# A change to a kernel

A Trainium2 kernel in raw Bass. Each change is traced through the code before it is run; then its result is given, and at the end why.

## The inputs

From the reference program:

~~~python
kernel_name = 'mk_prb_d1_jaxref_r4_a749c7'
~~~

The reference program's inputs, by name, type and shape:

~~~text
L0_attn_x: float32 [8, 512, 256]
L0_attn_Wq: float32 [256, 1024]
L0_attn_Wk: float32 [256, 1024]
L0_attn_Wv: float32 [256, 1024]
L0_attn_proj: float32 [64, 64]
L0_attn_Wo: float32 [1024, 256]
L0_attn_bo: float32 [256]
L0_ffn_g1: float32 [256]
L0_ffn_g2: float32 [256]
L0_ffn_wq: float32 [256, 256]
L0_ffn_wk: float32 [256, 64]
L0_ffn_wv: float32 [256, 64]
L0_ffn_wo: float32 [256, 256]
L0_ffn_gate: float32 [256, 4]
L0_ffn_w1: float32 [4, 256, 768]
L0_ffn_w2: float32 [4, 768, 256]
L0_ffn_w3: float32 [4, 256, 768]
~~~

## The kernel

This version passes the check below. Parts that the changes do not touch are left out, as marked.

~~~python
from contextlib import ExitStack
import concourse.bass as bass
from concourse import mybir
F32 = mybir.dt.float32
F32R = mybir.dt.float32r
BF16 = mybir.dt.bfloat16
ALU = mybir.AluOpType
ACT = mybir.ActivationFunctionType
AX = mybir.AxisListType.X
P = 128
B, S, D = 8, 512, 256
NJ = S // P
KT = D // P
LN_EPS = 1e-5
RMS_EPS = 1.1920928955078125e-07
LIN_EPS = 1e-6
NH, NKV, HD = 16, 4, 16
NU = NH // 2
NQ = NH // 4
PARTS_Q = ((0, 0), (16, 1), (48, 0))
PARTS_K = ((0, 0), (16, 0), (48, 1))
SHIFT_ROW = 32
P_OFF = (0, 512, 1024, 896)
LH, LD = 16, 64
INNER = LH * LD
NP_ = LH // 2
PW = 2 * LD + 1
CT = 32
NE, HID = 4, 768
NM = HID // P
class Steps:
    def __init__(self, sem, per):
        self.sem, self.per, self.b, self.k = sem, per, 0, 0
    def start(self, b):
        self.b, self.k = b, 0
    def link(self, eng, ins):
        self.k += 1
        assert self.k <= self.per, "more steps than counted"
        ins.then_inc(self.sem, 1)
        eng.wait_ge(self.sem, self.b * self.per + self.k)
    def end(self):
        assert self.k == self.per, (self.k, self.per)
def first(b):
    return isinstance(b, int) and b == 0
def mm3(nc, out, lh, ll, rh, rl, start, stop):
    nc.tensor.matmul(out, lh, rh, start=start, stop=False)
    nc.tensor.matmul(out, lh, rl, start=False, stop=False)
    return nc.tensor.matmul(out, ll, rh, start=False, stop=stop)
def softmax_attention(nc, x, g1, wq, wk, wv, wo, ident_d, mask_d, cos_d, sin_d, qk_d, y2_d, y2_stored, ident, load_ahead, zero_ahead):
# ... lines 50 to 52 left out
    with ExitStack() as ctx:
        def sb(name, shape, dt=F32):
            return ctx.enter_context(nc.sbuf_tensor(name, shape, dt))
        def sem(name):
            return ctx.enter_context(nc.semaphore(name))
# ... lines 58 to 63 left out
        WQ, WK, WV = 2 * D, 4 * 64, NKV * HD
# ... lines 65 to 95 left out
        ps = ctx.enter_context(nc.psum_tensor("ps", [P, 8, 512], F32))
        FRONT, MAXB, EXPB, PVB, TAILB = 0, 1, 4, 6, 7
# ... lines 98 to 134 left out
        NF, NM_, NX, NT = 9, 6 * NU, 5 * NU, 4
        STACKS = 1 + 2 * 3 + 2 * 3
        MUNITS = [(3, (0,)), (3, (1,)), (2, (0,)), (2, (1,)), (1, (0, 1)), (0, (0, 1))]
        XUNITS = [[(0, 0)], [(0, 1), (0, 3)], [(1, 0)], [(1, 1), (1, 3)], [(0, 2), (1, 2)]]
        T_ORDER = (2, 0, 1)
        STATS_AT, VALUES_AT, EXP_FROM = (0, 1, 3), 5, 8
        LAST_QUAD_AT = (0, 1, 2, 4)
        TAIL_AT = [6, 7, 9, 10, 12, 13, 15, 16]
        PV_PIECES = ((0,), (1,), (2, 3))
        def order(f, m, e, t):
            E = [("exp", u, k) for u in range(NU) for k in range(5)] if e is not None else []
# ... lines 146 to 148 left out
            def quad(n, last=""):
                return [("pv" + last, n, k) for k in range(len(PV_PIECES))] + [("ot" + last, n, 0)]
# ... lines 151 to 158 left out
            for i in range(NM_):
                if f is not None and i in STATS_AT:
                    out.append(("stats", 0, STATS_AT.index(i)))
                if m is not None:
                    out.append(("max", i // 6, i % 6))
                if t is not None and e is not None and i in LAST_QUAD_AT:
                    out.append(quad(NQ - 1, "_last")[LAST_QUAD_AT.index(i)])
                if m is not None and i == VALUES_AT:
                    out.append(("values", 0, 0))
                if t is not None and i in TAIL_AT:
                    out.append(("tail", *divmod(TAIL_AT.index(i), 2)))
                if f is not None and i in rows_at:
                    out.append(("rows", 0, rows_at.index(i)))
                if i >= (EXP_FROM if m is not None else 3):
                    exp()
                if f is not None and i in front_at:
                    out.append(("front", *divmod(front_at.index(i), 2)))
                elif ready:
                    out.append(ready.pop(0))
# ... lines 178 to 189 left out
        def quad_batch(what, e, t, par):
            return (t, par) if what.endswith("_last") else (e, 1 - par)
        def front_bank(e, n):
            return ps[:, FRONT if e is not None or n % 2 == 0 else EXPB, :]
        def exp_banks(m):
            return (EXPB, EXPB + 1) if m is not None else (EXPB, EXPB + 1, MAXB, MAXB + 1, MAXB + 2)
# ... lines 196 to 353 left out
        def act_part(act, f, m, e, t, par):
            for what, n, k in order(f, m, e, t):
                if what == "front" and n < KT and k:
                    act.wait_ge(front_psum, NF * f + n + 1)
                    nc.scalar.copy(xrT[0][:, n, :], front_bank(e, n)).then_inc(front_hi, 1)
                elif what == "exp":
                    i = 5 * n + k
                    act.wait_ge(exp_psum, NX * e + i + 1)
                    q = n // 2
                    if n % 2 == 0 and k == 0 and not (first(e) and q < 2):
                        act.wait_ge(pv_done, NQ * e + q - 1)
                    s, banks = 2 * (n % 2), exp_banks(m)
                    bank = ps[:, banks[i % len(banks)], :]
                    if k < 4:
                        h, kt = XUNITS[k][0]
                        o, w = prob[:, q % 2, s + h, P_OFF[kt]:P_OFF[kt] + 512], bank
                    else:
                        o = prob[:, q % 2, s:s + 2, P_OFF[2]:P_OFF[2] + 256]
                        w = bank.rearrange("p (a q) -> p a q", a=2)
                    nc.scalar.activation(o, w, ACT.Exp, scale=HD ** -0.5).then_inc(exp_done, 1)
                elif what in ("pv", "pv_last") and k == len(PV_PIECES) - 1:
                    b, _ = quad_batch(what, e, t, par)
                    act.wait_ge(pv_done, NQ * b + n + 1)
                    if not (first(b) and n < 2):
                        act.wait_ge(ot_psum, NQ * b + n - 1)
                    nc.scalar.copy(oT[:, n % 2, :], ps[:, PVB, :]).then_inc(pv_evac, 1)
                elif what == "tail" and n < KT and k:
                    act.wait_ge(tail_psum, NT * t + n + 1)
                    nc.scalar.copy(o2T[0][:, n, :], ps[:, TAILB, :]).then_inc(tail_hi, 1)
# ... lines 383 to 472 left out
        def zero_stacks(i):
            nc.gpsimd.memset(qs[i][:].bitcast(F32), 0.0)
            nc.gpsimd.memset(kp[i][:].bitcast(F32), 0.0).then_inc(zeros_ready, 1)
# ... lines 476 to 489 left out
            def halves(ap):
                return ap.rearrange("p k (h c) -> p k h c", c=HD)
# ... lines 492 to 546 left out
        def program(eng, part):
            part(eng, 0, None, None, None, 1)
            part(eng, 1, 0, None, None, 0)
            part(eng, 2, 1, 0, None, 1)
            part(eng, 3, 2, 1, 0, 0)
            with eng.Fori(1, B // 2 - 1) as i:
                m = 2 * i + 1
                part(eng, m + 1, m, m - 1, m - 2, 1)
                part(eng, m + 2, m + 1, m, m - 1, 0)
            part(eng, None, B - 1, B - 2, B - 3, 1)
            part(eng, None, None, B - 1, B - 2, 0)
            part(eng, None, None, None, B - 1, 1)
        block = ctx.enter_context(nc.Block())
        @block.sync
        def _(sp):
            sp.dma_start(ident[:], ident_d).then_inc(ident_loaded, 16)
            sp.dma_start(mask, mask_d).then_inc(ident_loaded, 16)
            sp.dma_start(g1c[:], g1.rearrange("(k p) -> p k", p=P), allow_slow_non_contiguous=True).then_inc(consts_loaded, 16)
            sp.dma_start(raw[:, :, 0:D], wq.rearrange("(k p) n -> p k n", p=P)).then_inc(weights_loaded, 16)
            sp.dma_start(raw[:, :, D:D + WV], wk.rearrange("(k p) n -> p k n", p=P)).then_inc(weights_loaded, 16)
            sp.dma_start(raw[:, :, D + WV:D + 2 * WV], wv.rearrange("(k p) n -> p k n", p=P)).then_inc(weights_loaded, 16)
            sp.dma_start(on2[:, 0:KT, :], wo.rearrange("(k p) n -> p k n", p=P)).then_inc(weights_loaded, 16)
            sp.dma_start(cos[:], cos_d).then_inc(consts_loaded, 16)
            sp.dma_start(sin[:], sin_d).then_inc(consts_loaded, 16)
            load_ahead(sp)
            program(sp, sync_part)
        @block.tensor
        def _(pe):
            pe.wait_ge(ident_loaded, 16 * 2)
            nc.tensor.transpose(ps[:, TAILB, 0:P], mask, ident[:]).then_inc(mask_turned, 1)
            program(pe, pe_part)
        @block.scalar
        def _(act):
            program(act, act_part)
        @block.gpsimd
        def _(pool):
            pool_prep.link(pool, nc.gpsimd.memset(mhalf[:], -0.5))
            pool.dma_start(x_sb[:], x_v[0]).then_inc(x_loaded, 16)
            program(pool, pool_part)
        @block.vector
        def _(dve):
            zero_ahead()
            program(dve, dve_part)
def linear_attention(nc, x, wk, wv, wo, bo, sel_d, y2_d, z_d, r1_d, ident, pblk, qs, ahead_loaded,
                     y2_stored, z_stored, r1_stored):
    def tiles(ap):
        return ap.rearrange("b (j p) d -> b p j d", p=P)
    x_v, y2_v, z_v, r1_v = map(tiles, (x, y2_d, z_d, r1_d))
    with ExitStack() as ctx:
        def sb(name, shape, dt=F32):
            return ctx.enter_context(nc.sbuf_tensor(name, shape, dt))
        def sem(name):
            return ctx.enter_context(nc.semaphore(name))
        bob = sb("bob", [P, D])
        mhalf = sb("mhalf2", [P, NJ])
        WQ, WK, WV = ([sb(f"{n}{i}", [P, KT, INNER], F32R) for i in range(2)] for n in ("WQ", "WK", "WV"))
        WO = [sb(f"WO{i}", [P, NP_, D], F32R) for i in range(2)]
        xn = sb("xn", [P, NJ, D])
        st = sb("st2", [P, NJ, 6])
        pad = sb("pad2", [P, 1])
        mv = sb("mv2", [P, NJ, 2])
        vin = sb("vin2", [P, NJ])
        inv = sb("inv2", [P, NJ])
        xb = sb("xb", [P, NJ, D])
        r1 = sb("r1", [P, NJ, D])
        xnT = [sb(f"xnT{i}", [P, KT, S], F32R) for i in range(2)]
        kf = sb("kf", [P, NJ, INNER])
        va = sb("va", [P, NJ, NP_, PW])
        epsb = sb("epsb", [P, 1])
        hm = sb("hm", [P, NP_, CT])
        SEL = sb("SEL", [P, NP_, P], F32R)
        lowm = sb("lowm", [P, 1])
        KV = [sb(f"KV{i}", [P, NP_, P], F32R) for i in range(2)]
        KW = [sb(f"KW{i}", [P, NP_, D], F32R) for i in range(2)]
        kss = sb("kss", [P, NP_, CT])
        qf = sb("qf", [P, NP_, S])
        rdT = sb("rdT", [P, S], F32R)
        NQR = 4
        kvf = qs[:, 0:2, :].rearrange("p a (q c) -> p (a q) c", c=P)
        rd, rh = qs[:, 3, :], qs[:, 2, :].bitcast(F32R)
        QS = [sb(f"QS{i}", [P, NP_, S], F32R) for i in range(2)]
        ps = ctx.enter_context(nc.psum_tensor("ps2", [P, 8, 512], F32))
        RING, KVB, DENB, DB, YB = 0, 2, 4, 5, 7
        NUM = [(KVB + i // 3, (i % 3) * PW) for i in range(NP_)]
        wk_loaded = sem("wk_loaded")
        wv_loaded = sem("wv_loaded")
        wo_loaded = sem("wo_loaded")
        turned = sem("w_turned")
        turned_copied = sem("w_turned_copied")
        folded = sem("w_folded")
        hi_made = sem("w_hi_made")
        wv_hi_made = sem("wv_hi_made")
        wo_split = sem("wo_split")
        sel_made = sem("sel_made")
        wo_hi_made = sem("wo_hi_made")
        lo_made = sem("w_lo_made")
        pool_lo_made = sem("w_pool_lo_made")
        zeros_ready = sem("zeros2_ready")
        mhalf_ready = sem("mhalf2_ready")
        sel_loaded = sem("sel_loaded")
        bob_loaded = sem("bob_loaded")
        ones_ready = sem("ones2_ready")
        x_loaded = sem("x2_loaded")
        y2_loaded = sem("y2_loaded")
        xb_loaded = sem("xb_loaded")
        stats_ready = sem("stats2_ready")
        roots_ready = sem("roots2_ready")
        ln_steps = Steps(sem("ln2_step"), 2)
        xn_ready = sem("xn_ready")
        r1_ready = sem("r1_ready")
        xb_ready = sem("xb_ready")
        ring_psum = sem("ring_psum")
        t_hi = sem("t_hi")
        ring_evac_dve = sem("ring_evac_dve")
        ring_evac_act = sem("ring_evac_act")
        kv_psum = sem("kv_psum")
        kv_evac = sem("kv_evac")
        kvt_psum = sem("kvt_psum")
        kv_hi = sem("kv_hi")
        kv_lo = sem("kv_lo")
        kss_ready = sem("kss_ready")
        den_psum = sem("den_psum")
        den_evac = sem("den_evac")
        rd_ready = sem("rd_ready")
        rd_hi = sem("rd_hi")
        rdt_ready = sem("rdt_ready")
        spread_psum = sem("spread_psum")
        qs_ready = sem("qs_ready")
        qs_hi = sem("qs_hi")
        qs_lo = sem("qs_lo")
        kw_psum = sem("kw_psum")
        kw_hi = sem("kw_hi")
        kw_lo = sem("kw_lo")
        y_psum = sem("y_psum")
        y_evac = sem("y_evac")
        NR = 16 + NP_ + KT
        NRD, NRA = 8 + NP_ + KT, 8
        SPREAD_AFTER = range(4, 4 + NP_)
        OUT_AFTER = range(13, 16)
        NKW = NP_ // 2
        def ring_free(eng, base, u):
            u -= 2
            if u < 0:
                eng.wait_ge(ring_evac_dve, NRD * base + KT + u + 1)
            elif u < 16 and u % 4 >= 2:
                eng.wait_ge(ring_evac_act, NRA * base + 2 * (u // 4) + u % 4 - 1)
            elif u < 16:
                eng.wait_ge(ring_evac_dve, NRD * base + KT + 2 * (u // 4) + u % 4 + 1)
            else:
                eng.wait_ge(ring_evac_dve, NRD * base + KT + 8 + (u - 16) + 1)
        def pe_turn(pe, n):
            for kt in range(KT):
                if not first(n):
                    ring_free(pe, n - 1, NR - KT + kt)
                if kt == 0:
                    pe.wait_ge(xn_ready, NJ * n + NJ)
                for j in range(NJ):
                    last = nc.tensor.transpose(ps[:, RING + kt, j * P:(j + 1) * P], xn[:, j, kt * P:(kt + 1) * P], ident[:])
                last.then_inc(ring_psum, 1)
        def pe_out(pe, e, j):
            if j == 0:
                pe.wait_ge(qs_lo, NP_ * (e + 1))
                pe.wait_ge(kw_lo, NKW * (e + 1))
            elif j == 2:
                pe.wait_ge(y_evac, 2 * e + 1)
            for p in range(NP_):
                l = [QS[i][:, p, j * P:(j + 1) * P] for i in range(2)]
                last = mm3(nc, ps[:, YB, (j % 2) * D:(j % 2 + 1) * D], *l, KW[0][:, p, :], KW[1][:, p, :],
                           p == 0, p == NP_ - 1)
            last.then_inc(y_psum, 1)
        def pe_spread(pe, e, p):
            if p == 0:
                pe.wait_ge(rdt_ready, e + 1)
            if p < 2:
                pe.wait_ge(kw_lo, NKW * (e + 1) - 1 + p)
            else:
                pe.wait_ge(qs_ready, NP_ * e + p - 1)
            nc.tensor.matmul(ps[:, DB + p % 2, :], SEL[:, p, :], rdT[:], start=True, stop=True).then_inc(spread_psum, 1)
        def pe_part(pe, b, n):
            pe.wait_ge(ring_evac_dve, NRD * b + KT)
            for u in range(16):
                j, w, half = u // 4, (WK, WK, WV, WV)[u % 4], u % 2
                ring_free(pe, b, u)
                for kt in range(KT):
                    l = [xnT[i][:, kt, j * P:(j + 1) * P] for i in range(2)]
                    r = [w[i][:, kt, half * 512:(half + 1) * 512] for i in range(2)]
                    last = mm3(nc, ps[:, RING + u % 2, :], *l, *r, kt == 0, kt == KT - 1)
                last.then_inc(ring_psum, 1)
                if first(b):
                    continue
                if u in SPREAD_AFTER:
                    pe_spread(pe, b - 1, SPREAD_AFTER.index(u))
                elif u in OUT_AFTER:
                    pe_out(pe, b - 1, OUT_AFTER.index(u))
            def query(p):
                ring_free(pe, b, 16 + p)
                for kt in range(KT):
                    l = [WQ[i][:, kt, p * P:(p + 1) * P] for i in range(2)]
                    last = mm3(nc, ps[:, RING + p % 2, :], *l, xnT[0][:, kt, :], xnT[1][:, kt, :], kt == 0, kt == KT - 1)
                last.then_inc(ring_psum, 1)
            def kw(i):
                if first(b) and i == 0:
                    pe.wait_ge(wo_split, 1)
                    pe.wait_ge(sel_made, 1)
                if i == 0:
                    pe.wait_ge(kv_lo, 2 * (b + 1))
                if i >= 2:
                    pe.wait_ge(kw_lo, NKW * b + i - 1)
                elif not first(b):
                    pe.wait_ge(qs_ready, NP_ * b - 1 + i)
                for a in range(2):
                    p = 2 * i + a
                    last = mm3(nc, ps[:, DB + i % 2, a * D:(a + 1) * D], KV[0][:, p, :], KV[1][:, p, :],
                               WO[0][:, p, :], WO[1][:, p, :], True, True)
                last.then_inc(kw_psum, 1)
            query(0)
            query(1)
            if not first(b):
                pe_out(pe, b - 1, NJ - 1)
            pe.wait_ge(ring_evac_dve, NRD * b + KT + 8)
            pe.wait_ge(ring_evac_act, NRA * (b + 1))
            for p in range(NP_):
                bank, at = NUM[p]
                for j in range(NJ):
                    last = nc.tensor.matmul(ps[:, bank, at:at + PW], kf[:, j, p * P:(p + 1) * P], va[:, j, p, :],
                                            start=(j == 0), stop=(j == NJ - 1))
            last.then_inc(kv_psum, 1)
            query(2)
            query(3)
            pe.wait_ge(kv_evac, b + 1)
            pe.wait_ge(kss_ready, b + 1)
            for p in range(NP_):
                last = nc.tensor.transpose(ps[:, KVB + p // 4, (p % 4) * P:(p % 4 + 1) * P], kvf[:, p, :], ident[:])
            last.then_inc(kvt_psum, 1)
            for p in range(4, NP_):
                query(p)
            kw(0)
            if n is not None:
                pe_turn(pe, n)
            kw(1)
            pe.wait_ge(ring_evac_dve, NRD * b + KT + 8 + NP_)
            for g in range(2):
                for c in range(4):
                    p = 4 * g + c
                    last = nc.tensor.matmul(ps[CT * c:CT * c + CT, DENB, :], kss[:, p, :], qf[:, p, :],
                                            start=(g == 0), stop=(g == 1), tile_position=(0, CT * c))
            last.then_inc(den_psum, 1)
            for i in range(2, NKW):
                kw(i)
        def pe_finish(pe, e):
            for p in range(NP_):
                pe_spread(pe, e, p)
            for j in range(NJ):
                pe_out(pe, e, j)
        def act_turn(act, n):
            for kt in range(KT):
                act.wait_ge(ring_psum, NR * n + kt + 1)
                nc.scalar.copy(xnT[0][:, kt, :], ps[:, RING + kt, :]).then_inc(t_hi, 1)
        def act_high(act, e, p):
            act.wait_ge(qs_ready, NP_ * e + p + 1)
            nc.scalar.copy(QS[0][:, p, :], qs[:, p % NQR, :]).then_inc(qs_hi, 1)
        HIGH_BEFORE = ((), (), (0, 1), (2,), (3, 4, 5), (6,), (7,), ())
        def act_part(act, b, n):
            if not first(b):
                act.wait_ge(kv_psum, b)
            for j in range(NJ):
                for h in range(2):
                    if not first(b):
                        for p in HIGH_BEFORE[2 * j + h]:
                            act_high(act, b - 1, p)
                    act.wait_ge(ring_psum, NR * b + KT + 4 * j + 2 + h + 1)
                    nc.scalar.copy(va[:, j, 4 * h:4 * h + 4, 0:P],
                                   ps[:, RING + h, :].rearrange("p (q c) -> p q c", c=P)).then_inc(ring_evac_act, 1)
                if j == 0 and not first(b):
                    act_rd(act, b - 1)
            act.wait_ge(kv_psum, b + 1)
            for bank in range(3):
                m = min(3, NP_ - 3 * bank)
                last = nc.scalar.copy(kvf[:, 3 * bank:3 * bank + m, :],
                                      ps[:, KVB + bank, 0:m * PW].rearrange("p (q c) -> p q c", c=PW)[:, :, 0:P])
            last.then_inc(kv_evac, 1)
            act.wait_ge(kvt_psum, b + 1)
            for a in range(2):
                nc.scalar.copy(diagonal(KV[0], a), diagonal(kvt, a)).then_inc(kv_hi, 1)
            for i in range(NKW):
                if i == 1 and n is not None:
                    act_turn(act, n)
                if i == 2:
                    act.wait_ge(den_psum, b + 1)
                    nc.scalar.activation(rd, ps[:, DENB, :], ACT.Identity, bias=epsb[:]).then_inc(den_evac, 1)
                act.wait_ge(kw_psum, NKW * b + i + 1)
                nc.scalar.copy(KW[0][:, 2 * i:2 * i + 2, :], ps[:, DB + i % 2, :].rearrange("p (a d) -> p a d", a=2)
                               ).then_inc(kw_hi, 1)
        def act_finish(act, e):
            act_rd(act, e)
            for p in range(NP_):
                act_high(act, e, p)
        def act_rd(act, e):
            act.wait_ge(rd_ready, e + 1)
            nc.scalar.copy(rh, rd).then_inc(rd_hi, 1)
        wq_raw = qs[:].rearrange("p a n -> p (a n)").rearrange("p (k n) -> p k n", k=KT)
        wo_raw = kf[:, 2:4, :].rearrange("p a n -> p (a n)").rearrange("p (k n) -> p k n", k=NP_)
        va_k = va[:, 0:2, :, :].rearrange("p j q c -> p (j q c)")[:, 0:KT * INNER].rearrange("p (k n) -> p k n", k=KT)
        kvt = ps[:, KVB:KVB + 2, :].rearrange("p b (q c) -> p (b q) c", c=P)
        def diagonal(t, a):
            return t[64 * a:64 * a + 64, :, LD * a:LD * a + LD]
        def dve_stats(dve, n):
            ln_steps.start(n)
            dve.wait_ge(x_loaded, 16 * (n + 1))
            for j in range(NJ):
                last = nc.vector.bn_stats(st[:, j, :], xn[:, j, :])
            ln_steps.link(dve, last)
            nc.vector.memset(pad[:], 0.0)
            for j in range(NJ):
                last = nc.vector.bn_aggr(mv[:, j, :], st[:, j, :])
            ln_steps.link(dve, last)
            nc.vector.tensor_scalar(vin[:], mv[:, :, 1:2].rearrange("p j o -> p (j o)"), LN_EPS, None,
                                    ALU.add).then_inc(stats_ready, 1)
            ln_steps.end()
        def dve_xn(dve, n):
            dve.wait_ge(roots_ready, n + 1)
            for j in range(NJ):
                nc.vector.tensor_scalar(xn[:, j, :], xn[:, j, :], mv[:, j, 0:1], inv[:, j:j + 1],
                                        ALU.subtract, ALU.mult).then_inc(xn_ready, 1)
        def dve_r1(dve, n):
            dve.wait_ge(xn_ready, NJ * (n + 1))
            dve.wait_ge(y2_loaded, 16 * (n + 1))
            nc.vector.tensor_tensor(r1[:], r1[:], xn[:], ALU.add).then_inc(r1_ready, 1)
        def dve_turn(dve, n):
            for kt in range(KT):
                dve.wait_ge(t_hi, KT * n + kt + 1)
                nc.vector.tensor_tensor(xnT[1][:, kt, :], ps[:, RING + kt, :], xnT[0][:, kt, :].bitcast(F32),
                                        ALU.subtract).then_inc(ring_evac_dve, 1)
        def dve_z(dve, e, i):
            dve.wait_ge(y_psum, NJ * e + 2 * i + 2)
            dve.wait_ge(xb_ready, e + 1)
            nc.vector.tensor_tensor(xb[:, 2 * i:2 * i + 2, :], ps[:, YB, :].rearrange("p (j d) -> p j d", j=2),
                                    xb[:, 2 * i:2 * i + 2, :], ALU.add).then_inc(y_evac, 1)
        def dve_scale(dve, e, p):
            dve.wait_ge(spread_psum, NP_ * e + p + 1)
            if p >= NQR:
                dve.wait_ge(qs_lo, NP_ * e + p - NQR + 1)
            nc.vector.tensor_tensor(qs[:, p % NQR, :], ps[:, DB + p % 2, :], qf[:, p, :], ALU.mult).then_inc(qs_ready, 1)
        SCALE_AFTER = ((), (), (0,), (1, 2, 3), (4,), (5, 6, 7), (), ())
        def dve_part(dve, b, n):
            if not first(b):
                dve.wait_ge(kv_psum, b)
            for j in range(NJ):
                if j == 1 and not first(b):
                    dve_rdt(dve, b - 1)
                if first(b) and j == 2:
                    dve.wait_ge(wo_split, 1)
                for h in range(2):
                    dve.wait_ge(ring_psum, NR * b + KT + 4 * j + h + 1)
                    nc.vector.tensor_scalar(kf[:, j, h * 512:(h + 1) * 512], ps[:, RING + h, :], 0.0, LIN_EPS,
                                            ALU.max, ALU.add).then_inc(ring_evac_dve, 1)
                    if not first(b):
                        for p in SCALE_AFTER[2 * j + h]:
                            dve_scale(dve, b - 1, p)
                    if h and j == 0 and not first(b):
                        dve_rd(dve, b - 1)
                if n is not None and j:
                    (dve_stats, dve_xn, dve_r1)[j - 1](dve, n)
            if not first(b):
                dve_z(dve, b - 1, 0)
            def query(p):
                if p == 0 and not first(b):
                    dve.wait_ge(qs_ready, NP_ * b)
                    dve.wait_ge(den_psum, b)
                dve.wait_ge(ring_psum, NR * b + KT + 16 + p + 1)
                nc.vector.tensor_scalar(qf[:, p, :], ps[:, RING + p % 2, :], 0.0, LIN_EPS,
                                        ALU.max, ALU.add).then_inc(ring_evac_dve, 1)
            def kw(i):
                dve.wait_ge(kw_hi, NKW * b + i + 1)
                nc.vector.tensor_tensor(KW[1][:, 2 * i:2 * i + 2, :], ps[:, DB + i % 2, :].rearrange("p (a d) -> p a d", a=2),
                                        KW[0][:, 2 * i:2 * i + 2, :].bitcast(F32), ALU.subtract).then_inc(kw_lo, 1)
            query(0)
            query(1)
            if not first(b):
                dve_z(dve, b - 1, 1)
            dve.wait_ge(kv_evac, b + 1)
            for bank in range(3):
                m = min(3, NP_ - 3 * bank)
                sums = ps[:, KVB + bank, 0:m * PW].rearrange("p (q c) -> p q c", c=PW)[:, :, P:P + 1]
                last = nc.vector.tensor_tensor(kss[:, 3 * bank:3 * bank + m, :], hm[:, 3 * bank:3 * bank + m, :],
                                               sums.broadcast_to([P, m, CT]), ALU.mult)
            last.then_inc(kss_ready, 1)
            query(2)
            query(3)
            for a in range(2):
                dve.wait_ge(kv_hi, 2 * b + a + 1)
                nc.vector.tensor_tensor(diagonal(KV[1], a), diagonal(kvt, a), diagonal(KV[0], a).bitcast(F32),
                                        ALU.subtract).then_inc(kv_lo, 1)
            for p in range(4, NP_):
                query(p)
            for i in range(NKW):
                if i == 1 and n is not None:
                    dve_turn(dve, n)
                kw(i)
        def dve_rd(dve, e):
            dve.wait_ge(den_evac, e + 1)
            nc.vector.reciprocal(rd, rd).then_inc(rd_ready, 1)
        def dve_rdt(dve, e):
            dve.wait_ge(rd_hi, e + 1)
            nc.vector.scalar_tensor_tensor(out=rdT[:], in0=rh.bitcast(F32), scalar=lowm[:, 0:1], in1=rd,
                                           op0=ALU.mult, op1=ALU.add).then_inc(rdt_ready, 1)
        def dve_finish(dve, e):
            dve_rd(dve, e)
            dve_rdt(dve, e)
            for p in range(NP_):
                dve_scale(dve, e, p)
            for p in range(NP_ // 2, NP_):
                dve.wait_ge(qs_hi, NP_ * e + p + 1)
                nc.vector.tensor_tensor(QS[1][:, p, :], qs[:, p % NQR, :], QS[0][:, p, :].bitcast(F32),
                                        ALU.subtract).then_inc(qs_lo, 1)
            for i in range(2):
                dve_z(dve, e, i)
        def pool_norm(pool, n):
            pool.wait_ge(stats_ready, n + 1)
            nc.gpsimd.tensor_tensor(inv[:], vin[:], mhalf[:], ALU.pow).then_inc(roots_ready, 1)
        def pool_bias(pool, b):
            pool.wait_ge(xb_loaded, 16 * (b + 1))
            nc.gpsimd.tensor_tensor(xb[:], xb[:], bob[:].unsqueeze(1).broadcast_to([P, NJ, D]),
                                    ALU.add).then_inc(xb_ready, 1)
        def pool_load(pool, n):
            if not first(n):
                pool.wait_ge(r1_ready, n)
                pool.wait_ge(ring_psum, NR * (n - 1) + KT)
            pool.dma_start(xn[:], x_v[n]).then_inc(x_loaded, 16)
        def pool_part(pool, b, n):
            if n is not None:
                pool_load(pool, n)
            if not first(b):
                pool_low(pool, b - 1, NP_)
            if n is not None:
                pool_norm(pool, n)
            pool_bias(pool, b)
        def pool_low(pool, e, n):
            for p in range(n):
                pool.wait_ge(qs_hi, NP_ * e + p + 1)
                nc.gpsimd.tensor_tensor(QS[1][:, p, :], qs[:, p % NQR, :], QS[0][:, p, :].bitcast(F32),
                                        ALU.subtract).then_inc(qs_lo, 1)
        def sync_load(sp, n):
            if not first(n):
                sp.wait_ge(r1_stored, 16 * n)
            sp.dma_start(r1[:], y2_v[n]).then_inc(y2_loaded, 16)
        def sync_part(sp, b, n):
            sp.wait_ge(r1_ready, b + 1)
            sp.dma_start(r1_v[b], r1[:]).then_inc(r1_stored, 16)
            if n is not None:
                sync_load(sp, n)
            if not first(b):
                sync_z(sp, b - 1)
                sp.wait_ge(z_stored, 16 * b)
            sp.dma_start(xb[:], x_v[b]).then_inc(xb_loaded, 16)
        def sync_z(sp, e):
            sp.wait_ge(y_evac, 2 * (e + 1))
            sp.dma_start(z_v[e], xb[:]).then_inc(z_stored, 16)
        def program(eng, part):
            part(eng, 0, 1)
            with eng.Fori(1, B - 1) as b:
                part(eng, b, b + 1)
            part(eng, B - 1, None)
        block = ctx.enter_context(nc.Block())
        @block.sync
        def _(sp):
            sp.dma_start(kf[:, 0:2, :], wk.rearrange("(k p) n -> p k n", p=P)).then_inc(wk_loaded, 16)
            sp.dma_start(va_k, wv.rearrange("(k p) n -> p k n", p=P)).then_inc(wv_loaded, 16)
            sp.dma_start(wo_raw, wo.rearrange("(k p) n -> p k n", p=P)).then_inc(wo_loaded, 16)
            sp.dma_start(qf[:, 4:7, :].rearrange("p a n -> p (a n)")[:, 0:NP_ * P + 1], sel_d).then_inc(sel_loaded, 16)
            sp.wait_ge(y2_stored, 16 * B)
            sync_load(sp, 0)
            sp.dma_start(bob[:], bo.rearrange("(a d) -> a d", a=1).broadcast_to([P, D])).then_inc(bob_loaded, 16)
            program(sp, sync_part)
            sync_z(sp, B - 1)
        @block.tensor
        def _(pe):
            for i in range(2):
                if i:
                    pe.wait_ge(wk_loaded, 16)
                else:
                    pe.wait_ge(ahead_loaded, 16 * 3)
                for p in range(NP_):
                    for kt in range(KT):
                        c = p * D + kt * P
                        last = nc.tensor.transpose(ps[:, c // 512, c % 512:c % 512 + P],
                                                   (wq_raw, kf)[i][:, kt, p * P:(p + 1) * P], ident[:])
                last.then_inc(turned, 1)
                pe.wait_ge(turned_copied, 2 * (i + 1))
                if i:
                    pe.wait_ge(lo_made, 1)
                for kt in range(KT):
                    for p in range(NP_):
                        c = p * P
                        last = nc.tensor.matmul(ps[:, 4 + 2 * kt + c // 512, c % 512:c % 512 + P],
                                                qf[:, p // 2, (p % 2) * D + kt * P:(p % 2) * D + (kt + 1) * P], pblk[:],
                                                start=True, stop=True)
                last.then_inc(folded, 1)
            pe_turn(pe, 0)
            pe.wait_ge(lo_made, 2)
            pe.wait_ge(ones_ready, 1)
            pe.wait_ge(zeros_ready, 2)
            program(pe, pe_part)
            pe_finish(pe, B - 1)
        @block.scalar
        def _(act):
            for i, w in enumerate((WQ, WK)):
                act.wait_ge(turned, i + 1)
                if i:
                    act.wait_ge(folded, 1)
                nc.scalar.copy(qf[:, 0:2, :], ps[:, 0:2, :]).then_inc(turned_copied, 1)
                if i:
                    act.wait_ge(wv_loaded, 16)
                    nc.scalar.copy(WV[0][:], va_k).then_inc(wv_hi_made, 1)
                act.wait_ge(folded, i + 1)
                for kt in range(KT):
                    nc.scalar.copy(w[0][:, kt, :].rearrange("p (b n) -> p b n", b=2),
                                   ps[:, 4 + 2 * kt:6 + 2 * kt, :]).then_inc(hi_made, 1)
            act_turn(act, 0)
            act.wait_ge(wo_loaded, 16)
            nc.scalar.copy(WO[0][:], wo_raw).then_inc(wo_hi_made, 1)
            act.wait_ge(lo_made, 2)
            act.wait_ge(pool_lo_made, 1)
            act.wait_ge(zeros_ready, 2)
            program(act, act_part)
            act_finish(act, B - 1)
        @block.gpsimd
        def _(pool):
            nc.gpsimd.memset(mhalf[:], -0.5).then_inc(mhalf_ready, 1)
            pool.wait_ge(mhalf_ready, 1)
            pool_load(pool, 0)
            pool_norm(pool, 0)
            pool.wait_ge(wv_hi_made, 1)
            nc.gpsimd.tensor_tensor(WV[1][:], va_k, WV[0][:].bitcast(F32), ALU.subtract).then_inc(pool_lo_made, 1)
            pool.wait_ge(pool_lo_made, 1)
            nc.gpsimd.memset(va[:, :, :, P:PW].rearrange("p j q c -> p (j q) c"), 1.0).then_inc(ones_ready, 1)
            pool.wait_ge(wo_hi_made, 1)
            nc.gpsimd.tensor_tensor(WO[1][:], wo_raw, WO[0][:].bitcast(F32), ALU.subtract).then_inc(wo_split, 1)
            pool.wait_ge(bob_loaded, 16)
            program(pool, pool_part)
            pool_low(pool, B - 1, NP_ // 2)
        @block.vector
        def _(dve):
            def turned_copy(i):
                dve.wait_ge(turned, i + 1)
                if i:
                    dve.wait_ge(folded, 1)
                nc.vector.tensor_copy(qf[:, 2:4, :], ps[:, 2:4, :]).then_inc(turned_copied, 1)
            def split(i):
                w = (WQ, WK)[i]
                for kt in range(KT):
                    dve.wait_ge(hi_made, KT * i + kt + 1)
                    last = nc.vector.tensor_tensor(w[1][:, kt, :].rearrange("p (b n) -> p b n", b=2),
                                                   ps[:, 4 + 2 * kt:6 + 2 * kt, :],
                                                   w[0][:, kt, :].rearrange("p (b n) -> p b n", b=2).bitcast(F32),
                                                   ALU.subtract)
                last.then_inc(lo_made, 1)
            turned_copy(0)
            nc.vector.memset(epsb[:], LIN_EPS)
            nc.vector.memset(hm[:], 0.0).then_inc(zeros_ready, 1)
            dve.wait_ge(zeros_ready, 1)
            for i in range(2):
                for c in range(0, P, CT):
                    last = nc.vector.tensor_copy(KV[i][:, :, c:c + CT], hm[:])
            last.then_inc(zeros_ready, 1)
            dve.wait_ge(zeros_ready, 2)
            for g in range(2):
                for a in range(2):
                    r = 2 * g + a
                    nc.vector.memset(hm[64 * a:64 * a + 64, 4 * g:4 * g + 4, r:r + CT // 2 + 1:CT // 2], 1.0)
            dve_stats(dve, 0)
            split(0)
            turned_copy(1)
            dve_xn(dve, 0)
            split(1)
            dve_turn(dve, 0)
            dve_r1(dve, 0)
            dve.wait_ge(sel_loaded, 16)
            nc.vector.tensor_copy(lowm[:], qf[:, 6, 0:1])
            nc.vector.tensor_copy(SEL[:].rearrange("p q c -> p (q c)"), qf[:, 4:6, :].rearrange("p a n -> p (a n)")
                                  ).then_inc(sel_made, 1)
            dve.wait_ge(sel_made, 1)
            program(dve, dve_part)
            dve_finish(dve, B - 1)
def experts(nc, g2, gate, w1, w2, w3, ident, z_d, r1_d, out, room, z_stored, r1_stored):
    def tiles(ap):
        return ap.rearrange("b (j p) d -> b p j d", p=P)
    z_v, r1_v, out_v = map(tiles, (z_d, r1_d, out))
    with ExitStack() as ctx:
        def sb(name, shape, dt=F32):
            return ctx.enter_context(nc.sbuf_tensor(name, shape, dt))
        def sem(name):
            return ctx.enter_context(nc.semaphore(name))
        g2c = sb("g2c", [P, KT])
        mhalf = sb("mhalf3", [P, NJ])
        graw = sb("graw", [P, KT, NE])
        W1, W3 = ([sb(f"{n}{i}", [P, NE, KT, HID], F32R) for i in range(2)] for n in ("W1_", "W3_"))
        W2 = [sb(f"W2_{i}", [P, NE, NM, D], F32R) for i in range(2)]
        G = [sb(f"G{i}", [P, KT, NE], F32R) for i in range(2)]
        WC, NST = KT * HID, 3
        staged = sb("staged", [P, NST, WC])
        r1, xf, acc = (sb(name, [P, NJ, D])[:] for name in ("r1_3", "xf", "acc"))
        sl, h32 = room[:, 0:2, :], room[:, 2:4, :]
        st = sb("st3", [P, NJ, 6])
        pad = sb("pad3", [P, 1])
        mv = sb("mv3", [P, NJ, 2])
        ms = sb("ms", [P, NJ])
        inv = sb("inv3", [P, NJ])
        xfT = [sb(f"xfT{i}", [P, KT, S], F32R) for i in range(2)]
        NHR = 3
        hT = [sb(f"hT{i}", [P, NHR, S], F32R) for i in range(2)]
        lg = sb("lg", [P, NJ, NE])
        lmax = sb("lmax", [P, NJ])
        le = sb("le", [P, NJ, NE])
        lsum = sb("lsum", [P, NJ])
        pr = sb("pr", [P, NJ, NE])
        over = sb("over", [P, NJ, NE, NE])
        rank = sb("rank", [P, NJ, NE])
        comb = sb("comb", [P, NJ, NE])
        ps = ctx.enter_context(nc.psum_tensor("ps3", [P, 8, 512], F32))
        YB = 4
        consts_loaded = sem("consts3_loaded")
        w_loaded = [sem(f"w3_loaded{i}") for i in range(NST)]
        hi_steps = Steps(sem("w3_hi"), 3 * NE)
        w_split = sem("w3_split")
        gate_steps0 = Steps(sem("gate_prep"), 2)
        zeros_ready = sem("zeros3_ready")
        r1_loaded = sem("r1_loaded")
        z_loaded = sem("z_loaded")
        n_steps = Steps(sem("norm3_step"), 3)
        ms_ready = sem("ms_ready")
        roots_ready = sem("roots3_ready")
        xf_ready = sem("xf_ready")
        acc_ready = sem("acc_ready")
        xt_psum = sem("xt_psum")
        xt_hi = sem("xt_hi")
        xt_lo = sem("xt_lo")
        gate_psum = sem("gate_psum")
        gate_steps = Steps(sem("gate_step"), 9)
        lg_ready = sem("lg_ready")
        lmax_ready = sem("lmax_ready")
        le_ready = sem("le_ready")
        ab_psum = sem("ab_psum")
        silu_done = sem("silu_done")
        h_ready = sem("h_ready")
        h_hi = sem("h_hi")
        h_lo = sem("h_lo")
        y_psum = sem("y3_psum")
        y_used = sem("y3_used")
        y_evac = sem("y3_evac")
        out_stored = sem("out_stored")
        NH_ = NE * NM
        def pe_turn(pe, n):
            if not first(n):
                pe.wait_ge(h_ready, NH_ * n)
            pe.wait_ge(xf_ready, NJ * (n + 1))
            for kt in range(KT):
                for j in range(NJ):
                    last = nc.tensor.transpose(ps[:, kt, j * P:(j + 1) * P], xf[:, j, kt * P:(kt + 1) * P], ident[:])
                last.then_inc(xt_psum, 1)
        def pe_gate(pe, n):
            pe.wait_ge(xt_lo, KT * (n + 1))
            for j in range(NJ):
                for kt in range(KT):
                    l = [xfT[i][:, kt, j * P:(j + 1) * P] for i in range(2)]
                    last = mm3(nc, ps[:, 2, j * NE:(j + 1) * NE], *l, G[0][:, kt, :], G[1][:, kt, :],
                               kt == 0, kt == KT - 1)
            last.then_inc(gate_psum, 1)
        def pe_part(pe, b, n):
            def hidden(i):
                e, m = divmod(i, NM)
                if first(b) and m == 0:
                    pe.wait_ge(w_split, 3 * e + 2)
                if i == 0:
                    pass
                elif i == 1:
# ... lines 1223 to 1251 left out
        def act_turn(act, n):
            for kt in range(KT):
                act.wait_ge(xt_psum, KT * n + kt + 1)
                nc.scalar.copy(xfT[0][:, kt, :], ps[:, kt, :]).then_inc(xt_hi, 1)
        def act_gate(act, n):
            act.wait_ge(lmax_ready, n + 1)
            nc.scalar.activation(le[:], lg[:], ACT.Exp).then_inc(le_ready, 1)
        def act_part(act, b, n):
            for i in range(NH_ + 1):
                if i < NH_:
                    act.wait_ge(ab_psum, NH_ * b + i + 1)
                    if i >= 2:
                        act.wait_ge(h_ready, NH_ * b + i - 1)
                    elif not first(b):
                        act.wait_ge(h_ready, NH_ * b)
                    nc.scalar.activation(sl[:, i % 2, :], ps[:, 2 * (i % 2), :], ACT.Silu).then_inc(silu_done, 1)
                if i:
                    k = i - 1
                    act.wait_ge(h_ready, NH_ * b + k + 1)
                    if k >= NHR:
                        act.wait_ge(y_used, NH_ * b + k - NHR + 1)
                    elif not first(b):
                        act.wait_ge(y_used, NH_ * b - NHR + k + 1)
                    nc.scalar.copy(hT[0][:, k % NHR, :], h32[:, k % 2, :]).then_inc(h_hi, 1)
                if i == GATE_AT[1]:
                    act_gate(act, b)
            if n is not None:
                act_turn(act, n)
# ... lines 1280 to 1299 left out
        def dve_turn(dve, n):
            for kt in range(KT):
                dve.wait_ge(xt_hi, KT * n + kt + 1)
                nc.vector.tensor_tensor(xfT[1][:, kt, :], ps[:, kt, :], xfT[0][:, kt, :].bitcast(F32),
                                        ALU.subtract).then_inc(xt_lo, 1)
        GATE_AT = (0, 2, 3)
        def dve_logits(dve, n):
            dve.wait_ge(gate_psum, n + 1)
            nc.vector.tensor_copy(lg[:], ps[:, 2, 0:NJ * NE].rearrange("p (j e) -> p j e", e=NE)).then_inc(lg_ready, 1)
        def wide(ap):
            return ap.unsqueeze(2).broadcast_to([P, NJ, NE])
        def dve_shift(dve, n):
            s = gate_steps
            s.start(n)
            dve.wait_ge(lg_ready, n + 1)
            s.link(dve, nc.vector.tensor_reduce(lmax[:], lg[:], AX, ALU.max))
            nc.vector.tensor_tensor(lg[:], lg[:], wide(lmax[:]), ALU.subtract).then_inc(lmax_ready, 1)
# ... lines 1317 to 1339 left out
        def dve_part(dve, b, n):
            def weigh(e):
                if e == 0:
                    dve.wait_ge(comb_ready, b + 1)
                    dve.wait_ge(acc_ready, b + 1)
                else:
                    dve.wait_ge(y_evac, NE * b + e)
                dve.wait_ge(y_used, NH_ * b + NM * (e + 1))
                for j in range(NJ):
                    last = nc.vector.scalar_tensor_tensor(out=acc[:, j, :], in0=ps[:, YB + j, 0:D], scalar=comb[:, j, e:e + 1],
                                                          in1=acc[:, j, :], op0=ALU.mult, op1=ALU.add)
                last.then_inc(y_evac, 1)
            for i in range(NH_):
                dve.wait_ge(silu_done, NH_ * b + i + 1)
                if i >= 2:
                    dve.wait_ge(h_lo, NH_ * b + i - 1)
                elif not first(b):
                    dve.wait_ge(h_lo, NH_ * b - 1 + i)
                nc.vector.tensor_tensor(h32[:, i % 2, :], sl[:, i % 2, :], ps[:, 2 * (i % 2) + 1, :],
                                        ALU.mult).then_inc(h_ready, 1)
                if i == GATE_AT[0]:
                    dve_shift(dve, b)
                if i == GATE_AT[2]:
                    dve_gate(dve, b)
                if i % NM == 1 and i > NM:
                    weigh(i // NM - 1)
                if first(b) and i % 2 == 0 and i < NH_ - NM:
                    dve_split(dve, 3 + i // 2)
                if i == 12 and n is not None:
                    dve_norm(dve, n)
            if n is not None:
                dve_turn(dve, n)
            weigh(NE - 1)
            if n is not None:
                dve_logits(dve, n)
        def pool_norm(pool, n):
            pool.wait_ge(ms_ready, n + 1)
            nc.gpsimd.tensor_tensor(inv[:], ms[:], mhalf[:], ALU.pow).then_inc(roots_ready, 1)
# ... lines 1378 to 1388 left out
        def pool_acc(pool, n):
            pool.wait_ge(z_loaded, 16 * (n + 1))
            pool.wait_ge(r1_loaded, 16 * (n + 1))
            nc.gpsimd.tensor_tensor(acc, acc, r1, ALU.add).then_inc(acc_ready, 1)
        def pool_load(pool, n):
            if first(n):
                pool.wait_ge(r1_stored, 16 * B)
            else:
                pool.wait_ge(acc_ready, n)
                pool.wait_ge(xf_ready, NJ * n)
            pool.dma_start(r1, r1_v[n]).then_inc(r1_loaded, 16)
# ... lines 1400 to 1405 left out
        def program(eng, part):
            part(eng, 0, 1)
            with eng.Fori(1, B - 1) as b:
                part(eng, b, b + 1)
            part(eng, B - 1, None)
        CH = [(e, k) for e in range(NE) for k in range(3)]
# ... lines 1412 to 1439 left out
        def _(sp):
            sp.dma_start(g2c[:], g2.rearrange("(k p) -> p k", p=P), allow_slow_non_contiguous=True).then_inc(consts_loaded, 16)
            sp.dma_start(graw[:], gate.rearrange("(k p) e -> p k e", p=P)).then_inc(consts_loaded, 16)
            sync_weights(sp, range(3))
            sp.wait_ge(z_stored, 16 * B)
            sp.dma_start(acc, z_v[0]).then_inc(z_loaded, 16)
            sync_weights(sp, range(3, len(CH)))
            program(sp, sync_part)
        @block.tensor
        def _(pe):
            pe.wait_ge(consts_loaded, 16 * 2)
            pe_turn(pe, 0)
            pe_gate(pe, 0)
            program(pe, pe_part)
        @block.scalar
        def _(act):
            act_turn(act, 0)
            program(act, act_part)
        @block.gpsimd
        def _(pool):
            nc.gpsimd.memset(mhalf[:], -0.5).then_inc(zeros_ready, 1)
            pool.wait_ge(zeros_ready, 1)
            pool_load(pool, 0)
            pool_norm(pool, 0)
            program(pool, pool_part)
        @block.vector
        def _(dve):
            nc.vector.memset(over[:], 0.0)
            dve.wait_ge(consts_loaded, 16 * 2)
            for kt in range(KT):
                last = nc.vector.tensor_scalar(G[0][:, kt, :], graw[:, kt, :], g2c[:, kt:kt + 1], None, ALU.mult)
            gate_steps0.link(dve, last)
            for kt in range(KT):
                last = nc.vector.scalar_tensor_tensor(out=G[1][:, kt, :], in0=graw[:, kt, :], scalar=g2c[:, kt:kt + 1],
                                                      in1=G[0][:, kt, :].bitcast(F32), op0=ALU.mult, op1=ALU.subtract)
            gate_steps0.link(dve, last)
            dve_norm(dve, 0)
            dve_turn(dve, 0)
            dve_split(dve, 0)
            dve_split(dve, 1)
            dve_logits(dve, 0)
            dve_split(dve, 2)
            program(dve, dve_part)
_INS = ['L0_attn_x', 'L0_attn_Wq', 'L0_attn_Wk', 'L0_attn_Wv', 'L0_attn_proj', 'L0_attn_Wo', 'L0_attn_bo',
        'L0_ffn_g1', 'L0_ffn_g2', 'L0_ffn_wq', 'L0_ffn_wk', 'L0_ffn_wv', 'L0_ffn_wo', 'L0_ffn_gate',
        'L0_ffn_w1', 'L0_ffn_w2', 'L0_ffn_w3']
def build(nc, t, out):
    qk_d = [nc.dram_tensor(f"qk_scratch{i}", (2, 3 * P, S), F32).ap() for i in range(2)]
    y2_d = nc.dram_tensor("y2_scratch", (B, S, D), F32).ap()
    z_d = nc.dram_tensor("z_scratch", (B, S, D), F32).ap()
    r1_d = nc.dram_tensor("r1_scratch", (B, S, D), F32).ap()
    with ExitStack() as ctx:
        ident, pblk, qs = (ctx.enter_context(nc.sbuf_tensor(name, shape, F32))
                           for name, shape in (("ident", [P, P]), ("pblk", [P, P]), ("qs", [P, 4, S])))
        pblk_zero, ahead_loaded, y2_stored, z_stored, r1_stored = (
            ctx.enter_context(nc.semaphore(name)) for name in ("pblk_zero", "ahead_loaded", "y2_stored", "z_stored", "r1_stored"))
# ... lines 1496 to 1501 left out
        def zero_ahead():
            nc.vector.memset(pblk[:], 0.0).then_inc(pblk_zero, 1)
# ... lines 1504 to 1511 left out
def constants():
# ... lines 1513 to 1522 left out
    angle = np.tile(np.concatenate([angle, angle], axis=-1).T, (P // HD, 1))
# ... lines 1524 to 1530 left out
def kernel(**inputs):
# ... lines 1532 to 1537 left out
    t = {n[3:]: nc.dram_tensor(n, a.shape, mybir.dt.from_np(a.dtype), kind="ExternalInput").ap()
         for n, a in arrays.items()}
    out = nc.dram_tensor("out", (B, S, D), F32, kind="ExternalOutput").ap()
# ... lines 1541 to 1544 left out
~~~

## The check

Each version is built for the chip and then run in the instruction-level simulator with its race detector on. The run must end, and the outputs must be finite and agree with the reference within bounds. A version can fail by a data race, a semaphore race, a deadlock, NaN or inf, wrong values, a read of memory that it has not written, or a refusal by the build. The simulator fills memory that was never written with NaN and refuses most reads of bytes that still belong to an earlier tile.

## Change 1, to the kernel above

~~~diff
--- before.py
+++ after.py
@@ -681,8 +681,8 @@
         y_evac = sem("y_evac")
         NR = 16 + NP_ + KT
         NRD, NRA = 8 + NP_ + KT, 8
-        SPREAD_AFTER = range(4, 4 + NP_)
-        OUT_AFTER = range(13, 16)
+        SPREAD_AFTER = range(5, 5 + NP_)
+        OUT_AFTER = {15: (0, 1)}
         NKW = NP_ // 2
         def ring_free(eng, base, u):
             u -= 2
@@ -736,8 +736,8 @@
                     continue
                 if u in SPREAD_AFTER:
                     pe_spread(pe, b - 1, SPREAD_AFTER.index(u))
-                elif u in OUT_AFTER:
-                    pe_out(pe, b - 1, OUT_AFTER.index(u))
+                for i in OUT_AFTER.get(u, ()):
+                    pe_out(pe, b - 1, i)
             def query(p):
                 ring_free(pe, b, 16 + p)
                 for kt in range(KT):
@@ -762,6 +762,7 @@
             query(0)
             query(1)
             if not first(b):
+                pe_out(pe, b - 1, NJ - 2)
                 pe_out(pe, b - 1, NJ - 1)
             pe.wait_ge(ring_evac_dve, NRD * b + KT + 8)
             pe.wait_ge(ring_evac_act, NRA * (b + 1))
@@ -805,7 +806,7 @@
         def act_high(act, e, p):
             act.wait_ge(qs_ready, NP_ * e + p + 1)
             nc.scalar.copy(QS[0][:, p, :], qs[:, p % NQR, :]).then_inc(qs_hi, 1)
-        HIGH_BEFORE = ((), (), (0, 1), (2,), (3, 4, 5), (6,), (7,), ())
+        HIGH_BEFORE = ((), (), (0,), (1,), (2, 3, 4), (5,), (6, 7), ())
         def act_part(act, b, n):
             if not first(b):
                 act.wait_ge(kv_psum, b)
@@ -887,7 +888,7 @@
             if p >= NQR:
                 dve.wait_ge(qs_lo, NP_ * e + p - NQR + 1)
             nc.vector.tensor_tensor(qs[:, p % NQR, :], ps[:, DB + p % 2, :], qf[:, p, :], ALU.mult).then_inc(qs_ready, 1)
-        SCALE_AFTER = ((), (), (0,), (1, 2, 3), (4,), (5, 6, 7), (), ())
+        SCALE_AFTER = ((), (), (), (0, 1, 2), (3,), (4, 5, 6), (7,), ())
         def dve_part(dve, b, n):
             if not first(b):
                 dve.wait_ge(kv_psum, b)
@@ -905,8 +906,8 @@
                             dve_scale(dve, b - 1, p)
                     if h and j == 0 and not first(b):
                         dve_rd(dve, b - 1)
-                if n is not None and j:
-                    (dve_stats, dve_xn, dve_r1)[j - 1](dve, n)
+                if n is not None and j in (1, 3):
+                    (dve_stats, dve_xn)[j // 2](dve, n)
             if not first(b):
                 dve_z(dve, b - 1, 0)
             def query(p):
@@ -924,6 +925,8 @@
             query(1)
             if not first(b):
                 dve_z(dve, b - 1, 1)
+            if n is not None:
+                dve_r1(dve, n)
             dve.wait_ge(kv_evac, b + 1)
             for bank in range(3):
                 m = min(3, NP_ - 3 * bank)
@@ -977,12 +980,14 @@
             if n is not None:
                 pool_load(pool, n)
             if not first(b):
-                pool_low(pool, b - 1, NP_)
+                pool_low(pool, b - 1, range(5))
             if n is not None:
                 pool_norm(pool, n)
+            if not first(b):
+                pool_low(pool, b - 1, range(5, NP_))
             pool_bias(pool, b)
-        def pool_low(pool, e, n):
-            for p in range(n):
+        def pool_low(pool, e, pairs):
+            for p in pairs:
                 pool.wait_ge(qs_hi, NP_ * e + p + 1)
                 nc.gpsimd.tensor_tensor(QS[1][:, p, :], qs[:, p % NQR, :], QS[0][:, p, :].bitcast(F32),
                                         ALU.subtract).then_inc(qs_lo, 1)
@@ -1084,7 +1089,7 @@
             nc.gpsimd.tensor_tensor(WO[1][:], wo_raw, WO[0][:].bitcast(F32), ALU.subtract).then_inc(wo_split, 1)
             pool.wait_ge(bob_loaded, 16)
             program(pool, pool_part)
-            pool_low(pool, B - 1, NP_ // 2)
+            pool_low(pool, B - 1, range(NP_ // 2))
         @block.vector
         def _(dve):
             def turned_copy(i):
@@ -1114,9 +1119,9 @@
                 for a in range(2):
                     r = 2 * g + a
                     nc.vector.memset(hm[64 * a:64 * a + 64, 4 * g:4 * g + 4, r:r + CT // 2 + 1:CT // 2], 1.0)
+            turned_copy(1)
+            split(0)
             dve_stats(dve, 0)
-            split(0)
-            turned_copy(1)
             dve_xn(dve, 0)
             split(1)
             dve_turn(dve, 0)
~~~

### Trace

1. Hunks, in order.
   - `SPREAD_AFTER` becomes 5..12 and `OUT_AFTER` becomes `{15: (0, 1)}`. This touches PE order and banks 5, 6 and 7.
   - The `elif` becomes a `for` over `OUT_AFTER.get(u, ())`.
   - `pe_out(NJ - 2)` moves behind `query(1)`.
   - `HIGH_BEFORE` moves the ACT copies from `qs` to `QS[0]`.
   - `SCALE_AFTER` moves the DVE writes of `qs`.
   - `dve_stats` stays at j=1, `dve_xn` moves to j=3, and `dve_r1` moves behind `dve_z(…, 1)`.
   - `pool_low` takes a sequence; pairs 0-4 run before `pool_norm` and 5-7 after it.
   - The tail call becomes `range(NP_ // 2)`.
   - In the prologue, `turned_copy(1)` and `split(0)` now precede `dve_stats(0)`.

2. Constants: NR=26, NRD=18, NRA=8, NKW=4, and e=b-1. DVE stage s=2j+h evacuates u=0,1,4,5,8,9,12,13. ACT stage s evacuates u=2,3,6,7,10,11,14,15. No ring evacuation is added or removed, so the `ring_free` arithmetic stands: u=6 needs 18b+5, which is the two turns plus u=0, 1 and 4.

3. Can PE reach the first spread? `ring_free(5)` needs u=3, evacuated at ACT s=1. At u=5 PE emits the ring unit, then `pe_spread(0)` waits for `rdt_ready` e+1. DVE issues `dve_rd` after s=1, ACT runs `act_rd` after its s=1, and DVE runs `dve_rdt` at the start of j=1. None needs more than u=3. The kw_lo wait of 4(e+1)-1 was met in the previous part. Spread 1 waits for 4(e+1), so both DB banks are free of kw data.

4. Middle trip, scales 0-2 at DVE s=3. DVE evacuates u=5 first, so PE may do u=7. Spread 0 follows u=5, spread 1 follows u=6 (needs u=4, DVE s=2), and spread 2 follows u=7 and needs `qs_ready` 8e+1, which is scale 0. ACT s=2 waits for scale 0 in high 0 before freeing u=6, needed only by u=8. ACT s=3 waits for scale 1 before freeing u=7, needed only by u=9. No cycle forms.

5. Scales 3-6. Scale 3 at s=4 needs spread 3, issued after u=8, which waits for `qs_ready` 8e+2. At s=5 the evacuation of u=9 precedes scales 4, 5 and 6.
   - Scale 4: spread 4 after u=9, and qs_lo 8e+1 from low 0.
   - Scale 5: spread 5 after u=10 (needs u=8), and qs_lo 8e+2.
   - Scale 6: spread 6 after u=11 (needs u=9, already freed), and qs_lo 8e+3. Low 2 needs high 2, first in ACT s=4, which needs only scale 2.
   
   High 4 waits for scale 4, which is ahead of scale 6. This closes.

6. Scale 7 and the ring end. u=12 needs u=10, freed at ACT s=4 after high 4. Spread 7 waits for `qs_ready` 8e+6, scale 5. DVE s=6 frees u=12 before scale 7, which needs qs_lo 8e+4 from low 3. u=13 needs u=11, behind high 5, i.e. scale 5. u=14 needs u=12. u=15 needs u=13, freed at DVE s=7. ACT s=6 waits for highs 6 and 7, hence scale 7, before freeing u=14, whose first need is query(0). All counts are met.

7. Does the Pool split starve anybody? Scales need lows 0-3 at most, all in the first group. Low 4 needs high 4, hence scale 4, which needs only low 0. `pool_norm(n)` then waits for `stats_ready` n+1, issued by DVE after s=3. Its inputs need `x_loaded`, and `pool_load` waits for `r1_ready` b+1 and `ring_psum` 26b+2, both from the previous part (or the prologue). `dve_xn` at j=3 waits for roots behind lows 0-4 only. Lows 5-7 need highs 5-7, all issued without `dve_xn`.

8. Are `qs` slots reused too early? Scale p≥4 waits for qs_lo 8e+p-3, so low p-4 is done; that low had waited for its high, so both readers are finished. `rh` is `qs[:, 2]` and `rd` is `qs[:, 3]`: scale 2 waits for spread_psum, which PE issued only after `rdt_ready`, so `dve_rdt` had completed. `kvf` in slots 0 and 1 was read by the transposes before `kvt_psum`, ahead of every spread on PE.

9. Output bank 7. After u=15, `pe_out(0)` waits for qs_lo 8(e+1) and kw_lo 4(e+1). `pe_out(1)` uses columns 256-511; its start clears bits over the bank, but group 0 is already complete, and the Trainium skill's PSUM page says that bits are cleared, not data. `dve_z(e, 0)` waits for y_psum 4e+2 before query(0). PE does queries 0 and 1 (u=14, 15 freed by ACT s=6, 7), then `pe_out(2)` waits for y_evac 2e+1. DVE reaches that before needing any query. `dve_z(e, 1)` waits for 4e+4, supplied by the two consecutive outputs. No cycle, no concurrent bank access. The next batch's `pe_out(0)` has kw_lo behind that `dve_z` on DVE.

10. `QS` and `KW` lifetimes. `pe_out(2)` and `(3)` both precede the KV matmuls and `kv_psum`. ACT waits for `kv_psum` b at the next part before any high, and Pool follows `qs_hi`. The KW rewrites follow `kw_psum`, later on PE. The moved reader stays inside its guard.

11. The `dve_r1` move. It waits for xn_ready 4(n+1) and y2_loaded 16(n+1). SP reaches `sync_load(n)` after `r1_ready` b+1 and the r1 store, without needing part b's z. The xn reload needs the later r1_ready n as well as the turn's ring_psum, so the longer-lived read is covered. `pe_turn` only reads xn and shares no write with `dve_r1`. The next store waits for r1_ready b+2. Counts keep one increment per batch.

12. First and last trips. For b=0, scales, highs and lows are skipped; stats(1) runs at j=1, `wo_split` is waited for at j=2, xn(1) runs at j=3 (`3 // 2` = 1). Pool issues the WO split before entering its program, so it does not depend on stats(1). For b=7, n is None: lows 0-4 and 5-7 run consecutively. In the finish, Pool does pairs 0-3 and DVE 4-7, as `range(NP_ // 2)` gives 0..3. All four call sites of `pool_low` pass or receive a sequence.

13. Prologue: does `turned_copy(1)` before `split(0)` form a cycle? It waits for turned 2 and folded 1. PE's second transposes wait for `wk_loaded` and turned_copied 2, not lo_made. `lo_made` 1 is awaited only after turned_copied 4. ACT makes hi 1 and 2 before its second copy, so `split(0)` proceeds. Folded 1 protects the reused `qf[:, 2:4]`; lo_made 1 protects banks 4-7.

14. Stats(0) now comes later. Pool waits for it in `pool_norm(0)` before the WV split, but neither `split(0)` nor PE's fold needs Pool. `bn_stats` to `bn_aggr` still passes through `ln_steps.link`, and `dve_xn` follows roots_ready. The `hm` memsets still have DVE completion waits before the first `kss` read.

15. Forecast: no fault follows. Left-out parts (`load_ahead`, `build`) are not touched. The riskiest access is scale 6 at DVE s=5, blocking on low 2 while PE and ACT wait around it; `dve.wait_ge(qs_lo, NP_ * e + p - NQR + 1)` guards the slot, and high 2 at the head of ACT s=4 supplies it. A pass is expected.

Verdict before the run: it passes the check (chance of passing: 92 in 100).

### Result

The version passed the check.

## Why change 1 passed

A near version deadlocked:

~~~text
DeadlockException: Deadlock detected!
simulate(): machine quiescent with 23 timeline(s) still parked — deadlock:
  core 0 I-12555: parked on SemWait { wait: SyncWait { sync_type: semaphore, id: 194, ant_name: Some("y_evac"), wait_mode: sem_ge_reg, wait_value: None, wait_reg: Some("SP_tmp_6810") }, receive_overhead_ns: 0 }
  core 0 I-7355: parked on SemWait { wait: SyncWait { sync_type: semaphore, id: 173, ant_name: Some("ring_evac_dve"), wait_mode: sem_ge_reg, wait_value: None, wait_reg: Some("PE_tmp_7352") }, receive_overhead_ns: 29 }
[cut]
~~~

From that version to this one (the hunks that bear on the fault; 5 others are left out):

~~~diff
--- before.py
+++ after.py
@@ -907,6 +907,6 @@
                     if h and j == 0 and not first(b):
                         dve_rd(dve, b - 1)
-                if n is not None and j:
-                    (dve_stats, dve_xn, dve_r1)[j - 1](dve, n)
+                if n is not None and j in (1, 3):
+                    (dve_stats, dve_xn)[j // 2](dve, n)
             if not first(b):
                 dve_z(dve, b - 1, 0)
@@ -979,10 +981,12 @@
                 pool_load(pool, n)
             if not first(b):
-                pool_low(pool, b - 1, NP_)
+                pool_low(pool, b - 1, range(5))
             if n is not None:
                 pool_norm(pool, n)
+            if not first(b):
+                pool_low(pool, b - 1, range(5, NP_))
             pool_bias(pool, b)
-        def pool_low(pool, e, n):
-            for p in range(n):
+        def pool_low(pool, e, pairs):
+            for p in pairs:
                 pool.wait_ge(qs_hi, NP_ * e + p + 1)
                 nc.gpsimd.tensor_tensor(QS[1][:, p, :], qs[:, p % NQR, :], QS[0][:, p, :].bitcast(F32),
~~~

The easiest place to break is DVE's wait for the next batch's roots. With the new `SCALE_AFTER`, scale 7 is issued after stage 6, the first half of j=2's successor, j=3.

In the near version `dve_xn` ran at the end of j=2, before scale 7. It waits `roots_ready`, n+1. Pool issued `pool_norm` only after all eight lows. Low 7 waits for `qs_hi` 8e+8, and ACT's high 7 waits for `qs_ready` 8e+8, which is scale 7 itself. This cycle is certain from the code.

The message fits. PE parks on `ring_evac_dve`: `ring_free` for u=14 needs u=12, value 18b+9, which DVE never evacuates. SP parks on `y_evac`, likely in `sync_z`. The printed part does not name the DVE, Pool and ACT waits.

Here `(dve_stats, dve_xn)[j // 2](dve, n)` puts xn after stage 7, behind scale 7. `pool_low(pool, b - 1, range(5))` puts the roots behind lows 0-4 only, which need at most scale 4. By the code either edit alone breaks this cycle (not run).

In the earlier passing kernel scales 5, 6 and 7 came at stage 5, before xn.

The deciding rule, from the code: an engine's blocking wait must not depend on its own later instruction.

On a chip. No chip run of this version is shown, and a pass in the simulator leaves that open.

The trace in hindsight. The forecast was right. Step 7 decided it: "`dve_xn` at j=3 waits for roots behind lows 0-4 only", together with step 6's placing of scale 7 at stage 6. Step 15 named scale 6's wait for low 2 as the riskiest place. That wait does close, but the near version broke at the roots.

Step 12 is false in "All four call sites of `pool_low`": there are three, two in `pool_part` and one in the tail. All three pass a sequence, so nothing changes.

The pass settles, for the simulator, the doubts about ring order, bank 7 and the prologue order. No step guessed at a left-out line.

To carry over. When work that feeds another engine's queue is moved later in a software pipeline, check each blocking wait now ahead of it: follow that wait through the other engines' program order and see whether it comes back to the moved instruction.
